# A change to a kernel

A Trainium2 kernel in raw Bass. Each change is traced through the code before it is run; then its result is given, and at the end why.

## The inputs

From the reference program:

~~~python
kernel_name = 'mk_seq_postln_d1_jaxref_r4_8599d7'
~~~

The reference program's inputs, by name, type and shape:

~~~text
L0_attn_x: float32 [8, 1024, 256]
L0_attn_wq: float32 [256, 64]
L0_attn_bq: float32 [64]
L0_attn_wk: float32 [256, 64]
L0_attn_bk: float32 [64]
L0_attn_wv: float32 [256, 64]
L0_attn_bv: float32 [64]
L0_attn_wo: float32 [64, 256]
L0_attn_bo: float32 [256]
L0_ffn_wqkv: float32 [2, 256, 1536]
L0_ffn_q_scale: float32 [2, 64]
L0_ffn_k_scale: float32 [2, 64]
L0_ffn_wo: float32 [2, 512, 256]
L0_ffn_ln_g: float32 [2, 256]
L0_ffn_ln_b: float32 [2, 256]
L0_ffn_w1: float32 [2, 256, 1364]
L0_ffn_b1: float32 [2, 1364]
L0_ffn_w2: float32 [2, 682, 256]
L0_ffn_b2: float32 [2, 256]
~~~

## The kernel

This version passes the check below. Parts that the changes do not touch are left out, as marked.

~~~python
from contextlib import ExitStack
import concourse.bass as bass
from concourse import mybir
ALU = mybir.AluOpType
ACT = mybir.ActivationFunctionType
AX = mybir.AxisListType
F32 = mybir.dt.float32
F32R = mybir.dt.float32r
P = 128
B = 8
S = 1024
NW = S // P
E = 256
KE = E // P
D = 64
H = 8
INNER = H * D
DEPTH = 2
HID = E * 4 * 2 // 3
HF = HID // P
HR = HID - HF * P
W1C = 2 * HF + 1
GR = 64
EPS = 1e-5
NORM_FLOOR = 1e-24
BIG = 3e38
MASK1 = 1e11
MASK2 = 1e24
O_QKV, O_WO = 0, KE * 3 * INNER
O_W1 = O_WO + (INNER // P) * E
O_W2 = O_W1 + KE * W1C * P
NWC = O_W2 + (HF + 1) * E
WCH = DEPTH * NWC // B
TABW = NW * 4 * D
ROWS = S + 1
PB1 = W1C
NPAR = E + 2 * KE + PB1
def post_norm_block(nc, x, wqk, wv, wo0, bqk, bvo, w_all, b2, par, tab_base, tab_scale, masks, cmask, eye, zrow, out):
    x_d = nc.dram_tensor("x_rows", [(DEPTH * B) * ROWS, E], F32).ap()
    mid_d = nc.dram_tensor("mid_rows", [B * ROWS, P], F32).ap()
    wh_d = nc.dram_tensor("w_high", [P, DEPTH * NWC], F32).ap()
    wl_d = nc.dram_tensor("w_low", [P, DEPTH * NWC], F32).ap()
    tab_d = nc.dram_tensor("rope_tables", [P, DEPTH * TABW], F32).ap()
    attention_phase(nc, x, wqk, wv, wo0, bqk, bvo, w_all, tab_base, tab_scale, cmask, eye, zrow,
                    x_d, mid_d, wh_d, wl_d, tab_d)
    layers_phase(nc, b2, par, masks, eye, x_d, mid_d, wh_d, wl_d, tab_d, out)
def need(engine, semaphore, value):
    if not isinstance(value, int) or value > 0:
        engine.wait_ge(semaphore, value)
def three_pass(pe, out, lhs, rhs, start, stop):
    (lh, ll), (rh, rl) = lhs, rhs
    pe.matmul(out, lh, rh, start=start, stop=False)
    pe.matmul(out, lh, rl, start=False, stop=False)
    return pe.matmul(out, ll, rh, start=False, stop=stop)
def attention_phase(nc, x, wqk, wv, wo0, bqk, bvo, w_all, tab_base, tab_scale, cmask, eye, zrow,
                    x_d, mid_d, wh_d, wl_d, tab_d):
    with ExitStack() as ctx:
        def sb(name, shape, dt=F32):
            return ctx.enter_context(nc.sbuf_tensor(name, shape, dt))
        def ps(name, shape):
            return ctx.enter_context(nc.psum_tensor(name, shape, F32))
        def sem(name):
            return ctx.enter_context(nc.semaphore(name))
# ... lines 64 to 97 left out
        py = ps("a_py", [P, 512])
# ... lines 99 to 116 left out
        CONSTS = 16 * (8 + DEPTH)
        def evacs(j):
            return (j + 1 + 3) // 4
        before = [sum(evacs(m) for m in range(j)) for j in range(NW + 1)]
        PER = before[NW]
        @block.sync
        def _(sp):
# ... lines 124 to 136 left out
            def batch(i, parity, more):
                b, nxt = 2 * i + parity, 1 - parity
                if more:
                    need(sp, p_xT, b * (NW // 2))
                    need(sp, s_xbo, b)
                    sp.dma_start(x_nat[:, nxt], x[bass.ds((b + 1) * S, S), :].rearrange("(t p) e -> p t e", p=P))\
                        .then_inc(x_in[nxt], 16)
                need(sp, s_rawl, b)
                sp.dma_start(raw[:], w_all[:, bass.ds(b * WCH, WCH)]).then_inc(raw_in, 16)
                for j in range(NW):
# ... lines 147 to 224 left out
        def _(dve):
# ... lines 226 to 231 left out
            with dve.Fori(0, B // 2) as i:
                for par_ in range(2):
# ... lines 234 to 246 left out
                    def softmax_low(j):
                        nk = j + 1
                        dve.wait_ge(p_s, NW * b + j + 1)
                        dve.memset(took[:, j:j + 1], 0.0)
                        dve.tensor_tensor_reduce(prob[:, j % 2, 0:nk * P], score[j % 2][:, 0:nk * P],
                                                 cm[:, S - nk * P:S], 1.0, BIG, ALU.add, ALU.min,
                                                 low[:, j:j + 1]).then_inc(s_low, 1)
                    def normalise_z(j):
                        dve.wait_ge(s_exp, NW * b + j + 1)
                        dve.reciprocal(rinv[:, j:j + 1], rsum[:, j:j + 1]).then_inc(s_rinv, 1)
                        dve.wait_ge(s_rinv, NW * b + j + 1)
                        dve.wait_ge(p_z, NW * b + j + 1)
                        dve.tensor_scalar(z[:, j % 2, 0:D], pz[:, 0:D], rinv[:, j:j + 1], None, ALU.mult).then_inc(z_done, 1)
                    def turned_z(j):
                        dve.wait_ge(p_zT, NW * b + j + 1)
                        dve.tensor_copy(zT[:, j % 2], py[0:D, 0:P]).then_inc(zT_done, 1)
                    def residual_stats(j):
                        dve.wait_ge(p_y, NW * b + j + 1)
                        dve.wait_ge(s_xbo, b + 1)
                        dve.tensor_tensor(y[:, j % 2], py[:, 0:E], x_bo[:, j], ALU.add).then_inc(y_done, 1)
                        dve.wait_ge(y_done, NW * b + j + 1)
                        dve.bn_stats(stats[:, j], y[:, j % 2])
                        dve.drain()
                        dve.bn_aggr(mv[:, j], stats[:, j]).then_inc(s_mv, 1)
                        dve.wait_ge(s_mv, NW * b + j + 1)
                        dve.tensor_scalar(mv[:, j, 1:2], mv[:, j, 1:2], EPS, None, ALU.add).then_inc(s_ve, 1)
                    def layernorm(j):
                        dve.wait_ge(s_rstd, NW * b + j + 1)
                        dve.wait_ge(x1_out[j % 2], 16 * (NW // 2) * b + 16 * (j // 2))
                        dve.tensor_scalar(x1[:, j % 2], y[:, j % 2], mv[:, j, 0:1], rstd[:, j:j + 1],
                                          ALU.subtract, ALU.mult).then_inc(x1_done, 1)
# ... lines 278 to 325 left out
                    def scores(j):
                        nk = j + 1
                        if j >= 2:
                            pe.wait_ge(s_low, NW * b + j - 1)
                        for c in range(0, nk * P, 512):
                            w = min(512, nk * P - c)
                            ins = pe.matmul(score[j % 2][:, c:c + w], qT[:, j * P:(j + 1) * P], kT[:, c:c + w],
                                            start=True, stop=True)
                        ins.then_inc(p_s, 1)
                    def turn_probs(j):
                        nk = j + 1
                        pe.wait_ge(s_exp, NW * b + j + 1)
                        for n in range(evacs(j)):
                            m = before[j] + n
                            if m >= 2:
                                pe.wait_ge(pT_done, PER * b + m - 1)
                            for c in range(4 * n, min(4 * n + 4, nk)):
                                ins = pe.transpose(turn[m % 2][:, (c - 4 * n) * P:(c - 4 * n + 1) * P],
                                                   prob[:, j % 2, c * P:(c + 1) * P], ident[:])
                            ins.then_inc(p_pT, 1)
                    def values(j):
                        pe.wait_ge(pT_done, PER * b + before[j + 1])
                        if j == 0:
                            pe.wait_ge(v_done, b + 1)
                        else:
                            pe.wait_ge(z_done, NW * b + j)
                        for c in range(j + 1):
                            ins = pe.matmul(pz[:, 0:D], pT[:, j % 2, c, :], v[:, c, :], start=c == 0, stop=c == j)
                        ins.then_inc(p_z, 1)
                    def turn_z(j):
                        pe.wait_ge(z_done, NW * b + j + 1)
                        pe.wait_ge(y_done, NW * b + j)
                        pe.transpose(py[:, 0:P], z[:, j % 2], ident[:]).then_inc(p_zT, 1)
                    def project(j):
                        pe.wait_ge(zT_done, NW * b + j + 1)
                        pe.matmul(py[:, 0:E], zT[:, j % 2], wo_s[:], start=True, stop=True).then_inc(p_y, 1)
# ... lines 362 to 373 left out
class Tile:
    def __init__(self, i, off, layer):
        self.i, self.off, self.layer = i, off, layer
        self.window = off % NW
        self.batch = i + off // NW
        self.first = self.window == 0
    def done(self, per, more=0):
        return per * NW * self.i + per * self.off + more
    def slot(self, ring):
        return self.off % ring
    def uses(self, ring, more=0):
        return NW // ring * self.i + self.off // ring + more
    def is_number(self, n):
        return isinstance(self.i, int) and NW * self.i + self.off == n
TILES = DEPTH * B * NW
LAYER = B * NW
LAG_MAX = 5
class Step:
    def __init__(self, i, w, layer=None):
        self.i, self.w, self.layer = i, w, layer
        self.even = w % 2 == 0
    def tile(self, lag):
        off = self.w - lag
        if isinstance(self.i, int):
            g = NW * self.i + off
            return Tile(self.i, off, g // LAYER) if 0 <= g < TILES else None
        return Tile(self.i, off, self.layer)
def all_steps(engine, step, peel_last=False):
    last = DEPTH * B - (1 if peel_last else 0)
    for w in range(NW):
        step(Step(0, w))
# ... lines 405 to 407 left out
    for w in range(NW):
        step(Step(B, w))
    with engine.Fori(B + 1, last) as i:
        for w in range(NW):
            step(Step(i, w, 1))
    if peel_last:
        for w in range(NW):
            step(Step(last, w))
    for w in range(LAG_MAX):
        step(Step(DEPTH * B, w))
def layers_phase(nc, b2, par, masks, eye, x_d, mid_d, wh_d, wl_d, tab_d, out):
    with ExitStack() as ctx:
        def sb(name, shape, dt=F32):
            return ctx.enter_context(nc.sbuf_tensor(name, shape, dt))
        def ps(name, shape):
            return ctx.enter_context(nc.psum_tensor(name, shape, F32))
        def sem(name):
            return ctx.enter_context(nc.semaphore(name))
# ... lines 426 to 435 left out
        sq = sb("squares", [P, 2 * H, D])
        ss = sb("norms_sq", [P, 2 * H])
        r = sb("inv_norm", [P, 2, 2 * H])
        rt = sb("norm_clipped", [P, 2 * H])
        rope_a, rope_b = sb("rope_cos", [P, 2, H, D]), sb("rope_sin", [P, 2, H, D])
        qn, kn = sb("q_rot", [P, INNER]), sb("k_rot", [P, INNER])
# ... lines 442 to 468 left out
        p_wide = [ps("p_wide0", [P, 512]), ps("p_wide1", [P, 512])]
        p_val = ps("p_values", [P, 512])
        p_mix = ps("p_mixed", [P, 512])
        consts_in = sem("consts_in")
        w_in = {n: sem(f"w_{n}_in") for n in ("qkv", "wo", "w1", "w2")}
        tab_in = sem("tab_in")
        x_in = [sem(f"x_in{n}") for n in range(4)]
        x1_in = [sem(f"x1_in{n}") for n in range(2)]
        mid_out = [sem(f"mid_out{n}") for n in range(2)]
        shifted_in = [sem(f"shifted_in{n}") for n in range(2)]
        x_out = [sem(f"x_out{n}") for n in range(2)]
        out_out = [sem(f"out_out{n}") for n in range(2)]
        pe_qT, pe_kT, pe_xT, pe_oT, pe_hT = (sem(f"pe_{n}_turned") for n in ("q", "k", "x", "o", "h"))
        pe_q, pe_k, pe_v = (sem(f"pe_{n}_product") for n in ("q", "k", "v"))
        pe_s, pe_pT, pe_pv = sem("pe_scores"), sem("pe_p_turned"), sem("pe_values")
        pe_wo, pe_w1, pe_w2 = sem("pe_wo"), sem("pe_w1"), sem("pe_w2")
        act_qT, act_kT, act_xT, act_oT, act_hT = (sem(f"act_{n}T_h") for n in ("q", "k", "x", "o", "h"))
        act_sq = [sem("act_q_squares"), sem("act_k_squares")]
        act_v, act_exp, act_pT = sem("act_v"), sem("act_exp"), sem("act_pT")
        act_gelu, act_gT = sem("act_gelu"), sem("act_gT_h")
        dve_qT, dve_kT, dve_xT, dve_oT, dve_hT = (sem(f"dve_{n}T_l") for n in ("q", "k", "x", "o", "h"))
        dve_least, dve_qr, dve_kr = sem("dve_least"), sem("dve_q_rope"), sem("dve_k_rope")
        dve_ss = [sem("dve_q_norms_sq"), sem("dve_k_norms_sq")]
        dve_rinv, dve_o, dve_mid = sem("dve_rinv"), sem("dve_o"), sem("dve_mid")
        dve_mv, dve_hn, dve_hv = sem("dve_mean_var"), sem("dve_h_norm"), sem("dve_hT")
        dve_gt, dve_gT = sem("dve_gated"), sem("dve_gT_l")
        dve_x, dve_fmv, dve_out = sem("dve_x_new"), sem("dve_f_mean_var"), sem("dve_out")
        pool_half = sem("pool_half")
        pool_ve, pool_rstd, pool_fve, pool_frstd = (sem(f"pool_{n}") for n in ("ve", "rstd", "fve", "frstd"))
        pool_r1, pool_res = sem("pool_residual_part"), sem("pool_residual")
        pool_q, pool_ka, pool_k = (sem(f"pool_{n}") for n in ("q", "k_sum", "k"))
        pool_rt = [sem("pool_q_clip"), sem("pool_k_clip")]
        pool_r = [sem("pool_q_inv_norm"), sem("pool_k_inv_norm")]
        block = ctx.enter_context(nc.Block())
        CONSTS = 16 * (3 + DEPTH)
        w_at = {"qkv": (O_QKV, O_WO), "wo": (O_WO, O_W1), "w1": (O_W1, O_W2), "w2": (O_W2, NWC)}
        def weight(name, chunks):
            a, b = w_at[name]
            return tuple(t[:, a:b].rearrange("p (k n) -> p k n", k=chunks) for t in (wh, wl))
        wqkv, wo, w1, w2 = (weight("qkv", KE), weight("wo", INNER // P), weight("w1", KE), weight("w2", HF + 1))
        def blocks_of(t):
            own = t.slot(2)
            return [own] if t.first else [1 - own, own]
        def key_columns(t):
            own = t.slot(2)
            return slice(own * P, own * P + P) if t.first else slice(0, 2 * P)
        def pair_done(t, per, more=0):
            return per * (NW // 2) * t.i + per * (t.off // 2) + more
        @block.sync
        def _(sp):
            def load_weights(name, layer):
                a, b = w_at[name]
                c = layer * NWC
                sp.dma_start(wh[:, a:b].bitcast(F32), wh_d[:, c + a:c + b]).then_inc(w_in[name], 16)
                sp.dma_start(wl[:, a:b].bitcast(F32), wl_d[:, c + a:c + b]).then_inc(w_in[name], 16)
            def load_tables(layer):
                sp.dma_start(tab[:], tab_d[:, layer * TABW:(layer + 1) * TABW].rearrange(
                    "p (w c d) -> p w c d", w=NW, c=4)).then_inc(tab_in, 16)
            def load_x(t):
                row = t.batch * ROWS + 1 + t.window * P
                n = t.slot(4)
                sp.dma_start(x_sb[:, n, 0:E], x_d[bass.ds(row, P), :]).then_inc(x_in[n], 16)
                sp.dma_start(x_sb[:, n, E:E + P], x_d[bass.ds(row - 1, P), P:E]).then_inc(x_in[n], 16)
# ... lines 532 to 543 left out
            def step(st_):
                if st_.i is not None and isinstance(st_.i, int) and st_.i == B:
                    if st_.w == 0:
                        sp.wait_ge(pe_v, LAYER)
                        load_weights("qkv", 1)
                        sp.wait_ge(dve_qr, LAYER)
                        load_tables(1)
                    if st_.w == 2:
# ... lines 552 to 559 left out
                t = st_.tile(1)
                if t and t.layer == 1:
                    need(sp, pool_res, t.done(1, -1))
                    row = (t.batch - B) * ROWS + 1 + t.window * P
                    sp.dma_start(x1[:, t.slot(2)], x_d[bass.ds(row, P), :]).then_inc(x1_in[t.slot(2)], 16)
                t = st_.tile(3)
                if t:
                    need(sp, mid_out[t.slot(2)], 16 * t.uses(2, 1))
                    prev = Tile(t.i, t.off - 1, t.layer)
                    need(sp, mid_out[prev.slot(2)], 16 * prev.uses(2, 1))
                    row = mid_row(t) - 1
                    sp.dma_start(shifted[:, t.slot(2)], mid_d[bass.ds(row, P), :]).then_inc(shifted_in[t.slot(2)], 16)
                t = st_.tile(5)
# ... lines 573 to 576 left out
                t = st_.tile(2)
# ... lines 578 to 581 left out
                t = st_.tile(-2)
                if t:
                    need(sp, dve_mid, t.done(1, -3))
                    if t.layer == 1:
                        for back in (0, 1):
                            src = Tile(t.i - B, t.off - back, 0)
                            need(sp, x_out[src.slot(2)], 16 * src.uses(2, 1))
                    load_x(t)
                t = st_.tile(5)
# ... lines 591 to 594 left out
            def mid_row(t):
                return (t.batch - t.layer * B) * ROWS + 1 + t.window * P
# ... lines 597 to 602 left out
        def _(pool):
# ... lines 604 to 607 left out
            def step(st_):
                t = st_.tile(5)
# ... lines 610 to 615 left out
                t = st_.tile(3)
                if t:
                    n = t.slot(2)
                    pool.wait_ge(dve_mv, t.done(1, 1))
                    pool.tensor_tensor(ve[:, n:n + 1], mv[:, n, 1:2], eps[:, 0:1], ALU.add).then_inc(pool_ve, 1)
                    pool.wait_ge(pool_ve, t.done(1, 1))
                    pool.tensor_tensor(rstd[:, n:n + 1], ve[:, n:n + 1], half[:, 0:1], ALU.pow).then_inc(pool_rstd, 1)
                t = st_.tile(2)
                if t:
                    pool.wait_ge(dve_mid, t.done(1, 1))
                    need(pool, dve_x, t.done(1, -3))
                    n = t.slot(4)
                    if t.layer == 0:
                        pool.tensor_tensor(res[:, n], mid[:, t.slot(2)], b2_s[:, 0], ALU.add).then_inc(pool_res, 1)
                    else:
                        pool.tensor_tensor(res[:, n], mid[:, t.slot(2)], b2_s[:, 1], ALU.add).then_inc(pool_r1, 1)
                        pool.wait_ge(x1_in[t.slot(2)], 16 * t.uses(2, 1 - LAYER // 2))
                        pool.wait_ge(pool_r1, t.done(1, 1 - LAYER))
                        pool.tensor_tensor(res[:, n], res[:, n], x1[:, t.slot(2)], ALU.add).then_inc(pool_res, 1)
                t = st_.tile(0)
                if t:
                    slot = t.slot(2)
                    def inverse_norms(n):
                        heads = slice(n * H, (n + 1) * H)
                        pool.tensor_scalar(rt[:, heads], ss[:, heads], NORM_FLOOR, None, ALU.max).then_inc(pool_rt[n], 1)
                        pool.wait_ge(pool_rt[n], t.done(1, 1))
                        pool.tensor_tensor(r[:, slot, heads], rt[:, heads], half[:, heads], ALU.pow)\
                            .then_inc(pool_r[n], 1)
                    pool.wait_ge(dve_ss[1], t.done(1, 1))
                    pool.tensor_tensor(rope_a[:, 1], rope_a[:, 1], rope_b[:, 1], ALU.add).then_inc(pool_ka, 1)
                    inverse_norms(1)
                    pool.wait_ge(pool_r[1], t.done(1, 1))
                    pool.wait_ge(pool_ka, t.done(1, 1))
                    need(pool, pe_kT, t.done(1))
                    pool.tensor_tensor(kn[:].rearrange("p (h d) -> p h d", h=H), rope_a[:, 1],
                                       r[:, slot, H:2 * H].unsqueeze(2).to_broadcast([P, H, D]), ALU.mult)\
                        .then_inc(pool_k, 1)
                    pool.wait_ge(dve_ss[0], t.done(1, 1))
                    need(pool, pe_qT, t.done(1))
                    pool.tensor_tensor(qn[:].rearrange("p (h d) -> p h d", h=H), rope_a[:, 0], rope_b[:, 0], ALU.add)\
                        .then_inc(pool_q, 1)
                    inverse_norms(0)
            all_steps(pool, step)
        @block.scalar
        def _(act):
            act.wait_ge(consts_in, CONSTS)
            def step(st_):
                t, u = st_.tile(0), st_.tile(-1)
                def turned_x(u):
                    act.wait_ge(pe_xT, u.done(1, 1))
                    act.activation(xT_h[:], p_mix[:, 0:E].rearrange("p (k t) -> p k t", k=KE), ACT.Copy).then_inc(act_xT, 1)
                if t and t.is_number(0):
                    turned_x(t)
                a = st_.tile(1)
                if a:
                    act.wait_ge(pe_qT, a.done(1, 1))
                    act.activation(qT_h[:], p_turn[0][:].rearrange("p (c t) -> p c t", t=P), ACT.Copy).then_inc(act_qT, 1)
                    act.wait_ge(pe_kT, a.done(1, 1))
                    act.activation(kT_h[:, :, a.slot(2), :], p_turn[1][:].rearrange("p (c t) -> p c t", t=P), ACT.Copy)\
                        .then_inc(act_kT, 1)
                c = st_.tile(2)
                if c:
                    act.wait_ge(pe_oT, c.done(1, 1))
                    act.activation(oT_h[:], p_val[:].rearrange("p (k t) -> p k t", t=P), ACT.Copy).then_inc(act_oT, 1)
                def probabilities(group):
                    cols = key_columns(a)
                    for h in range(4 * group, 4 * group + 4):
                        act.wait_ge(dve_least, a.done(H, h + 1))
                        act.activation(prob[:, h, cols], prob[:, h, cols], ACT.Exp, bias=least[:, h:h + 1],
                                       scale=-1.0, accum_out=rsum[:, h:h + 1]).then_inc(act_exp, 1)
                def squares(n, product):
                    act.wait_ge(product, t.done(1, 1))
                    need(act, dve_ss[n], t.done(1))
                    act.activation(sq[:, n * H:(n + 1) * H], p_wide[1 - n][:].rearrange("p (h d) -> p h d", h=H),
                                   ACT.Square).then_inc(act_sq[n], 1)
                def turned_probs(group):
                    own = blocks_of(a)
                    for n in range(2):
                        act.wait_ge(pe_pT, a.done(4, 2 * group + n + 1))
                        src = p_turn[n][:].rearrange("p (h b t) -> p h b t", h=2, b=2)
                        act.activation(pT[:, group, 2 * n:2 * n + 2, own[0] if a.first else slice(0, 2), :],
                                       src[:, :, own[0] if a.first else slice(0, 2), :], ACT.Copy).then_inc(act_pT, 1)
                if a:
                    probabilities(0)
                if t:
                    squares(1, pe_k)
                if a:
                    probabilities(1)
                    turned_probs(0)
                if t:
                    squares(0, pe_q)
                if a:
                    turned_probs(1)
                f = st_.tile(4)
                if st_.even and f:
                    act.wait_ge(dve_hv, pair_done(f, 1, 1))
                    act.activation(hT_h[:], hv[:], ACT.Copy).then_inc(act_hT, 1)
                if t:
                    act.wait_ge(pe_v, t.done(1, 1))
                    act.activation(v[:, t.slot(4)], p_wide[0][:], ACT.Copy).then_inc(act_v, 1)
                if u and not (st_.even and f):
                    turned_x(u)
                if st_.even and f:
                    def gate(n):
                        act.wait_ge(pe_w1, pair_done(f, HF + 1, n + 1))
                        need(act, dve_gt, pair_done(f, HF + 1, n - 1))
                        bank = p_wide[(n + 1) % 2]
                        col = 2 * KE + HF + n
                        if n < HF:
                            act.activation(gel[:, n % 2], bank[:, 2 * P:4 * P], ACT.Gelu,
                                           bias=par_s[:, f.layer, col:col + 1]).then_inc(act_gelu, 1)
                        else:
                            act.activation(gel[0:HR, n % 2], bank[GR:GR + HR, 0:2 * P], ACT.Gelu,
                                           bias=par_s[GR:GR + HR, f.layer, col:col + 1]).then_inc(act_gelu, 1)
                    def high(n):
                        rows = P if n < HF else HR
                        act.wait_ge(dve_gt, pair_done(f, HF + 1, n + 1))
                        act.activation(gT_h[0:rows, n], gt[0:rows, n % 3], ACT.Copy).then_inc(act_gT, 1)
                    gate(0)
# ... lines 735 to 742 left out
        def _(dve):
            dve.wait_ge(consts_in, CONSTS)
            def step(st_):
                a, t, c, g, e = (st_.tile(n) for n in (1, 0, 2, 3, 5))
                u, f = st_.tile(-1), st_.tile(4)
                def turned_x(u):
                    dve.wait_ge(act_xT, u.done(1, 1))
                    dve.tensor_tensor(xT_l[:], p_mix[:, 0:E].rearrange("p (k t) -> p k t", k=KE),
                                      xT_h[:].bitcast(F32), ALU.subtract).then_inc(dve_xT, 1)
# ... lines 752 to 764 left out
                if e:
# ... lines 766 to 768 left out
                    if e.layer == 0:
                        need(dve, x_out[n], 16 * e.uses(2))
                    elif e.is_number(LAYER) or e.is_number(LAYER + 1):
                        dve.wait_ge(x_out[n], 16 * LAYER // 2)
# ... lines 773 to 778 left out
                    dve.wait_ge(shifted_in[n], 16 * g.uses(2, 1))
                    dve.bn_stats(st[:, n, 0], mid[:, n, 0:P])
                    dve.bn_stats(st[:, n, 1], shifted[:, n])
                final = e and e.layer == 1
                if g or final:
                    dve.drain()
                if g:
                    dve.bn_aggr(mv[:, g.slot(2)], st[:, g.slot(2)]).then_inc(dve_mv, 1)
                if final:
                    dve.bn_aggr(fmv[:, e.slot(2)], fst[:, e.slot(2)]).then_inc(dve_fmv, 1)
                def least_of(group):
                    cols = key_columns(a)
                    dve.wait_ge(pe_s, a.done(2, group + 1))
                    if group == 0:
                        dve.wait_ge(pool_r[0], a.done(1, 1))
                    at = 2 * a.slot(2) + group
                    dve.memset(took[:, at:at + 1], 0.0)
                    for h in range(4 * group, 4 * group + 4):
                        c0 = h % 4 // 2 * 2 * P
                        dve.tensor_tensor_reduce(prob[:, h, cols], p_score[h % 2][:, c0 + cols.start:c0 + cols.stop],
                                                 mask[:, a.slot(2), cols], r[:, a.slot(2), h:h + 1], BIG,
                                                 ALU.add, ALU.min, least[:, h:h + 1]).then_inc(dve_least, 1)
                def rotary(n, raised, last):
                    dve.wait_ge(act_sq[n], t.done(1, 1))
                    need(dve, last, t.done(1))
                    if n == 1 and (t.is_number(0) or t.is_number(LAYER)):
                        dve.wait_ge(tab_in, 16 * (t.layer + 1))
                    bank = p_wide[1 - n]
                    src = bank[:].rearrange("p (h s d) -> p h s d", h=H, s=2)
                    table = tab[:, t.window].rearrange("p c (s d) -> p c s d", s=2)
                    dve.tensor_tensor(rope_a[:, n], bank[:].rearrange("p (h d) -> p h d", h=H),
                                      tab[:, t.window, 2 * n].unsqueeze(1).to_broadcast([P, H, D]), ALU.mult)
                    dst = rope_b[:, n].rearrange("p h (s d) -> p h s d", s=2)
                    for s in range(2):
                        ins = dve.tensor_tensor(dst[:, :, s], src[:, :, 1 - s],
                                                table[:, 2 * n + 1, s].unsqueeze(1).to_broadcast([P, H, D // 2]),
                                                ALU.mult)
                    ins.then_inc(raised, 1)
                    need(dve, pool_r[n], t.done(1))
                    dve.tensor_reduce(ss[:, n * H:(n + 1) * H], sq[:, n * H:(n + 1) * H], AX.X, ALU.add)\
                        .then_inc(dve_ss[n], 1)
                def values(group):
                    if group == 0:
                        dve.wait_ge(act_exp, a.done(H, H))
                        dve.reciprocal(rinv[:], rsum[:]).then_inc(dve_rinv, 1)
                        dve.wait_ge(dve_rinv, a.done(1, 1))
                        need(dve, pe_oT, a.done(1))
                    dve.wait_ge(pe_pv, a.done(2, group + 1))
                    dve.tensor_tensor(o[:, group * 256:(group + 1) * 256].rearrange("p (h d) -> p h d", h=4),
                                      p_val[:, 0:256].rearrange("p (h d) -> p h d", h=4),
                                      rinv[:, 4 * group:4 * group + 4].unsqueeze(2).to_broadcast([P, 4, D]),
                                      ALU.mult).then_inc(dve_o, 1)
                if a:
                    least_of(0)
                if g:
                    n = g.slot(2)
                    dve.wait_ge(pool_rstd, g.done(1, 1))
                    need(dve, pe_hT, g.uses(2))
                    dve.tensor_scalar(hn[:, n, 0:P], mid[:, n, 0:P], mv[:, n, 0:1], rstd[:, n:n + 1],
                                      ALU.subtract, ALU.mult)
                    dve.tensor_scalar(hn[:, n, P:E], shifted[:, n], mv[:, n, 0:1], rstd[:, n:n + 1],
                                      ALU.subtract, ALU.mult).then_inc(dve_hn, 1)
                if e and e.layer == 1:
                    n = e.slot(2)
                    dve.wait_ge(pool_frstd, e.done(1, 1 - LAYER))
                    need(dve, out_out[n], 16 * e.uses(2, -LAYER // 2))
                    dve.tensor_scalar(fo[:, n], xf[:, n], fmv[:, n, 0:1], frstd[:, n:n + 1],
                                      ALU.subtract, ALU.mult).then_inc(dve_out, 1)
                if a:
                    least_of(1)
                if c:
                    n = c.slot(2)
                    dve.wait_ge(pe_wo, c.done(1, 1))
                    need(dve, mid_out[n], 16 * c.uses(2))
                    need(dve, pool_res, c.done(1, -1))
                    dve.tensor_tensor(mid[:, n], p_mix[:, 0:E], x_sb[:, c.slot(4), 0:E], ALU.add).then_inc(dve_mid, 1)
                if t:
                    rotary(1, dve_kr, pool_k)
                    rotary(0, dve_qr, pool_q)
                if a:
                    values(0)
                if st_.even and f:
                    dve.wait_ge(pe_hT, pair_done(f, 1, 1))
                    for k in range(KE):
                        ins = dve.tensor_scalar(hv[:, k], p_mix[:, k * 2 * P:(k + 1) * 2 * P],
                                                par_s[:, f.layer, k:k + 1], par_s[:, f.layer, KE + k:KE + k + 1],
                                                ALU.mult, ALU.add)
                    ins.then_inc(dve_hv, 1)
                    dve.wait_ge(act_hT, pair_done(f, 1, 1))
                    dve.tensor_tensor(hT_l[:], hv[:], hT_h[:].bitcast(F32), ALU.subtract).then_inc(dve_hT, 1)
                elif u:
                    turned_x(u)
                if a:
                    values(1)
                if st_.even and f:
                    def gated(n):
                        rows = P if n < HF else HR
                        col = 2 * KE + (n if n < HF else 2 * HF)
                        dve.wait_ge(act_gelu, pair_done(f, HF + 1, n + 1))
                        need(dve, act_gT, pair_done(f, HF + 1, n - 2))
                        need(dve, dve_gT, pair_done(f, HF + 1, n - 2))
                        dve.scalar_tensor_tensor(gt[0:rows, n % 3], p_wide[(n + 1) % 2][0:rows, 0:2 * P],
                                                 par_s[0:rows, f.layer, col:col + 1], gel[0:rows, n % 2],
                                                 ALU.add, ALU.mult).then_inc(dve_gt, 1)
                    def low(n):
                        rows = P if n < HF else HR
                        dve.wait_ge(act_gT, pair_done(f, HF + 1, n + 1))
                        dve.tensor_tensor(gT_l[0:rows, n], gt[0:rows, n % 3], gT_h[0:rows, n].bitcast(F32),
                                          ALU.subtract).then_inc(dve_gT, 1)
                    gated(0)
                    for n in range(1, HF + 1):
# ... lines 890 to 896 left out
        def _(pe):
            pe.wait_ge(consts_in, CONSTS)
            def step(st_):
                a, t, c, e = (st_.tile(n) for n in (1, 0, 2, 5))
                f = st_.tile(4) if st_.even else None
                u = st_.tile(-1)
                last_mid, last_pair = st_.tile(3), st_.tile(5)
                def mixed_bank_free():
                    if last_mid:
                        pe.wait_ge(dve_mid, last_mid.done(1, 1))
                    elif st_.tile(6):
                        pe.wait_ge(dve_x, st_.tile(6).done(1, 1))
                    if not st_.even and last_pair:
                        pe.wait_ge(dve_hv, pair_done(last_pair, 1, 1))
                def arrived(name, tile):
                    if tile.is_number(0) or tile.is_number(LAYER):
                        pe.wait_ge(w_in[name], 32 * (tile.layer + 1))
                def turn_qk():
                    need(pe, act_pT, a.done(4))
                    for n, (src, ready, raised) in enumerate(((qn, pool_q, pe_qT), (kn, pool_k, pe_kT))):
                        pe.wait_ge(ready, a.done(1, 1))
                        for m in range(H // 2):
                            ins = pe.transpose(p_turn[n][:, m * P:(m + 1) * P], src[:, m * P:(m + 1) * P], ident[:])
                        ins.then_inc(raised, 1)
                def scores(group):
                    if group == 0:
                        pe.wait_ge(dve_qT, a.done(1, 1))
                        pe.wait_ge(dve_kT, a.done(1, 1))
                        need(pe, dve_least, a.done(H))
                    else:
                        pe.wait_ge(dve_least, a.done(H, 4))
                    cols = key_columns(a)
                    for h in range(4 * group, 4 * group + 4):
                        rows, m, c0 = slice(h % 2 * D, (h % 2 + 1) * D), h // 2, h % 4 // 2 * 2 * P
                        kh, kl = (x_[rows, m].rearrange("p b t -> p (b t)")[:, cols] for x_ in (kT_h, kT_l))
                        ins = three_pass(pe, p_score[h % 2][:, c0 + cols.start:c0 + cols.stop],
                                         (qT_h[rows, m], qT_l[rows, m]), (kh, kl), True, True)
                    ins.then_inc(pe_s, 1)
                def turn_probs(group):
                    for n in range(2):
                        pe.wait_ge(act_exp, a.done(H, 4 * group + 2 * n + 2))
                        if group == 1:
                            pe.wait_ge(act_pT, a.done(4, n + 1))
                        for hh in range(2):
                            h = 4 * group + 2 * n + hh
                            for b in blocks_of(a):
                                ins = pe.transpose(p_turn[n][:, (2 * hh + b) * P:(2 * hh + b + 1) * P],
                                                   prob[:, h, b * P:(b + 1) * P], ident[:])
                        ins.then_inc(pe_pT, 1)
                def values(group):
                    if group == 0:
                        pe.wait_ge(act_v, a.done(1, 1))
                        if c:
                            pe.wait_ge(dve_oT, c.done(1, 1))
                    else:
                        pe.wait_ge(dve_o, a.done(2, 1))
                    pe.wait_ge(act_pT, a.done(4, 2 * group + 2))
                    blocks = blocks_of(a)
                    for hh in range(4):
                        h = 4 * group + hh
                        for b in blocks:
                            slot = a.slot(4) if b == a.slot(2) else (a.off - 1) % 4
                            ins = pe.matmul(p_val[:, hh * D:(hh + 1) * D], pT[:, group, hh, b],
                                            v[:, slot, h * D:(h + 1) * D], start=b == blocks[0], stop=b == blocks[-1])
                    ins.then_inc(pe_pv, 1)
                def project(n, bank, raised):
                    for k in range(KE):
                        cols = slice(n * INNER, (n + 1) * INNER)
                        ins = three_pass(pe, bank[:], (xT_h[:, k], xT_l[:, k]), (wqkv[0][:, k, cols], wqkv[1][:, k, cols]),
                                         k == 0, k == KE - 1)
                    ins.then_inc(raised, 1)
                def turn_x(u):
                    n = u.slot(4)
                    pe.wait_ge(x_in[n], 32 * u.uses(4, 1))
                    for k in range(KE):
                        ins = pe.transpose(p_mix[:, k * P:(k + 1) * P], x_sb[:, n, k * E:k * E + P], ident[:])
                    ins.then_inc(pe_xT, 1)
                if t and t.is_number(0):
                    turn_x(t)
                if a:
                    turn_qk()
                if c:
                    pe.wait_ge(dve_o, c.done(2, 2))
                    for m in range(INNER // P):
                        ins = pe.transpose(p_val[:, m * P:(m + 1) * P], o[:, m * P:(m + 1) * P], ident[:])
                    ins.then_inc(pe_oT, 1)
                if e:
                    if t:
                        pe.wait_ge(dve_xT, t.done(1, 1))
                    else:
                        mixed_bank_free()
                    arrived("w2", e)
                    pair = Tile(e.i, e.off - e.slot(2), e.layer)
                    pe.wait_ge(dve_gT, pair_done(pair, HF + 1, HF + 1))
                    c0 = e.slot(2) * P
                    for n in range(HF + 1):
                        rows = P if n < HF else HR
                        ins = three_pass(pe, p_mix[:, 0:E], (gT_h[0:rows, n, c0:c0 + P], gT_l[0:rows, n, c0:c0 + P]),
                                         (w2[0][0:rows, n], w2[1][0:rows, n]), n == 0, n == HF)
                    ins.then_inc(pe_w2, 1)
                if a:
                    scores(0)
                if t:
                    if not e:
                        pe.wait_ge(dve_xT, t.done(1, 1))
                    need(pe, act_v, t.done(1))
                    if not st_.even and last_pair:
                        pe.wait_ge(dve_gt, pair_done(last_pair, HF + 1, HF + 1))
                    arrived("qkv", t)
                    project(1, p_wide[0], pe_k)
                if c:
                    if e:
                        pe.wait_ge(dve_x, e.done(1, 1))
                    pe.wait_ge(dve_oT, c.done(1, 1))
                    arrived("wo", c)
                    for m in range(INNER // P):
                        ins = three_pass(pe, p_mix[:, 0:E], (oT_h[:, m], oT_l[:, m]), (wo[0][:, m], wo[1][:, m]),
                                         m == 0, m == INNER // P - 1)
                    ins.then_inc(pe_wo, 1)
                if a:
                    scores(1)
                    turn_probs(0)
                if t:
                    need(pe, dve_qr, t.done(1))
                    project(0, p_wide[1], pe_q)
                if f:
                    if c:
                        pe.wait_ge(dve_mid, c.done(1, 1))
                    elif e:
                        pe.wait_ge(dve_x, e.done(1, 1))
                    pe.wait_ge(dve_hn, f.done(1, 2))
                    for k in range(KE):
                        for m in range(2):
                            ins = pe.transpose(p_mix[:, (2 * k + m) * P:(2 * k + m + 1) * P],
                                               hn[:, m, k * P:(k + 1) * P], ident[:])
                    ins.then_inc(pe_hT, 1)
                if a:
                    values(0)
                    turn_probs(1)
                if t:
                    pe.wait_ge(dve_kr, t.done(1, 1))
                    project(2, p_wide[0], pe_v)
                if u and not f:
                    if c:
                        pe.wait_ge(dve_mid, c.done(1, 1))
                    elif t:
                        pe.wait_ge(dve_xT, t.done(1, 1))
                    turn_x(u)
                if a:
                    values(1)
                if f:
                    pe.wait_ge(dve_hT, pair_done(f, 1, 1))
                    arrived("w1", f)
                    for n in range(HF + 1):
                        if n == 0 and t:
                            pe.wait_ge(dve_qr, t.done(1, 1))
                        elif n == 1 and t:
                            pe.wait_ge(act_v, t.done(1, 1))
                        elif n >= 2:
                            pe.wait_ge(dve_gt, pair_done(f, HF + 1, n - 1))
                        bank = p_wide[(n + 1) % 2]
                        parts = [(n, 0, P), (HF + n, 2 * P, P)] if n < HF else [(2 * HF, 0, GR + HR)]
                        for chunk, at, width in parts:
                            for k in range(KE):
                                cols = slice(chunk * P, chunk * P + width)
                                ins = three_pass(pe, bank[0:width, at:at + 2 * P],
                                                 (w1[0][:, k, cols], w1[1][:, k, cols]), (hT_h[:, k], hT_l[:, k]),
                                                 k == 0, k == KE - 1)
                        ins.then_inc(pe_w1, 1)
                        if u and n == 1:
                            pe.wait_ge(dve_hv, pair_done(f, 1, 1))
                            turn_x(u)
            all_steps(pe, step, peel_last=True)
def kernel(**inputs):
    import numpy as np
    import concourse.bacc as bacc
    from concourse.bass_utils import run_bass_kernel_spmd
    a = {n.removeprefix("L0_"): np.asarray(v) for n, v in inputs.items()}
    def chunks(w, width=None):
        rows = -(-w.shape[0] // P) * P
        full = np.zeros((rows, w.shape[1]), w.dtype)
        full[:w.shape[0]] = w
        return full.reshape(rows // P, P, w.shape[1]).transpose(1, 0, 2)
    def by_chunk(w):
        tail = np.zeros(w.shape[:-1] + (P,), w.dtype)
        tail[..., 0:HR] = w[..., HF * P:HID]
        tail[..., GR:GR + HR] = w[..., HID + HF * P:]
        return np.concatenate([w[..., 0:HF * P], w[..., HID:HID + HF * P], tail], axis=-1)
# ... lines 1085 to 1098 left out
    angle = np.tile((pos[:, None] * inv_freq[None, :]).astype(f), (1, 2)).astype(np.float64)
    base = ((half_idx + f(0.4 * D)) / f(1.4 * D)).astype(f).astype(np.float64)
    power = ((pos - S // 2) / f(P // 2)).astype(np.float64)
    decay = np.tile(base[None, :] ** power[:, None], (1, 2))
# ... lines 1103 to 1105 left out
    tab_base = tab_base.astype(f).reshape(NW, P, 4 * D).transpose(1, 0, 2)
    i, j = np.arange(P)[:, None], np.arange(P)[None, :]
    own, prev = np.where(j > i, f(MASK2), f(0)), np.where(j < i, f(MASK2), f(0))
    masks = np.stack([np.concatenate([own, prev], 1), np.concatenate([prev, own], 1)], axis=1)
    cmask = np.zeros((P, S), f)
    cmask[:, S - P:] = np.where(j > i, f(MASK1), f(0))
    arrays = {
# ... lines 1113 to 1115 left out
        "wo0": a["attn_wo"],
        "bqk": np.concatenate([a["attn_bq"], a["attn_bk"]])[:, None],
        "bvo": np.concatenate([a["attn_bv"], a["attn_bo"]]),
        "w_all": w_all,
# ... lines 1120 to 1130 left out
    t = {n[3:]: nc.dram_tensor(n, v.shape, F32, kind="ExternalInput").ap() for n, v in arrays.items()}
    out = nc.dram_tensor("out_rows", (B * S, E), F32, kind="ExternalOutput").ap()
# ... lines 1133 to 1136 left out
~~~

## The check

Each version is built for the chip and then run in the instruction-level simulator with its race detector on. The run must end, and the outputs must be finite and agree with the reference within bounds. A version can fail by a data race, a semaphore race, a deadlock, NaN or inf, wrong values, a read of memory that it has not written, or a refusal by the build. The simulator fills memory that was never written with NaN and refuses most reads of bytes that still belong to an earlier tile. The race detector takes semaphore waits and drains, with what follows from them, as order. Queue order serves between TensorE's matmuls and transposes, except in the row-tile case below; on another engine it does not order a compute instruction's write after an earlier compute instruction's read, whatever the distance. It also counts as data races, when nothing orders them, two engines on one PSUM bank and 32-partition quadrant, reads included; two matmuls from different row tiles of one tiling mode into one bank and quadrant; and two Pool instructions in which different Q7 cores both read or both write the same 16 partitions, the cores being counted from each operand's start partition. A wait on an engine's compute instruction covers its earlier compute instructions. Most reads of SBUF or PSUM bytes last written under another tensor's name are refused, padding included.

## Change 1, to the kernel above

~~~diff
--- before.py
+++ after.py
@@ -489,6 +489,7 @@
         dve_qT, dve_kT, dve_xT, dve_oT, dve_hT = (sem(f"dve_{n}T_l") for n in ("q", "k", "x", "o", "h"))
         dve_least, dve_qr, dve_kr = sem("dve_least"), sem("dve_q_rope"), sem("dve_k_rope")
         dve_ss = [sem("dve_q_norms_sq"), sem("dve_k_norms_sq")]
+        dve_rt = [sem("dve_q_clip"), sem("dve_k_clip")]
         dve_rinv, dve_o, dve_mid = sem("dve_rinv"), sem("dve_o"), sem("dve_mid")
         dve_mv, dve_hn, dve_hv = sem("dve_mean_var"), sem("dve_h_norm"), sem("dve_hT")
         dve_gt, dve_gT = sem("dve_gated"), sem("dve_gT_l")
@@ -497,7 +498,6 @@
         pool_ve, pool_rstd, pool_fve, pool_frstd = (sem(f"pool_{n}") for n in ("ve", "rstd", "fve", "frstd"))
         pool_r1, pool_res = sem("pool_residual_part"), sem("pool_residual")
         pool_q, pool_ka, pool_k = (sem(f"pool_{n}") for n in ("q", "k_sum", "k"))
-        pool_rt = [sem("pool_q_clip"), sem("pool_k_clip")]
         pool_r = [sem("pool_q_inv_norm"), sem("pool_k_inv_norm")]
         block = ctx.enter_context(nc.Block())
         CONSTS = 16 * (3 + DEPTH)
@@ -637,11 +637,10 @@
                     slot = t.slot(2)
                     def inverse_norms(n):
                         heads = slice(n * H, (n + 1) * H)
-                        pool.tensor_scalar(rt[:, heads], ss[:, heads], NORM_FLOOR, None, ALU.max).then_inc(pool_rt[n], 1)
-                        pool.wait_ge(pool_rt[n], t.done(1, 1))
+                        pool.wait_ge(dve_rt[n], t.done(1, 1))
                         pool.tensor_tensor(r[:, slot, heads], rt[:, heads], half[:, heads], ALU.pow)\
                             .then_inc(pool_r[n], 1)
-                    pool.wait_ge(dve_ss[1], t.done(1, 1))
+                    pool.wait_ge(dve_kr, t.done(1, 1))
                     pool.tensor_tensor(rope_a[:, 1], rope_a[:, 1], rope_b[:, 1], ALU.add).then_inc(pool_ka, 1)
                     inverse_norms(1)
                     pool.wait_ge(pool_r[1], t.done(1, 1))
@@ -650,7 +649,7 @@
                     pool.tensor_tensor(kn[:].rearrange("p (h d) -> p h d", h=H), rope_a[:, 1],
                                        r[:, slot, H:2 * H].unsqueeze(2).to_broadcast([P, H, D]), ALU.mult)\
                         .then_inc(pool_k, 1)
-                    pool.wait_ge(dve_ss[0], t.done(1, 1))
+                    pool.wait_ge(dve_qr, t.done(1, 1))
                     need(pool, pe_qT, t.done(1))
                     pool.tensor_tensor(qn[:].rearrange("p (h d) -> p h d", h=H), rope_a[:, 0], rope_b[:, 0], ALU.add)\
                         .then_inc(pool_q, 1)
@@ -700,8 +699,8 @@
                 if t:
                     squares(1, pe_k)
                 if a:
+                    turned_probs(0)
                     probabilities(1)
-                    turned_probs(0)
                 if t:
                     squares(0, pe_q)
                 if a:
@@ -798,8 +797,8 @@
                         dve.tensor_tensor_reduce(prob[:, h, cols], p_score[h % 2][:, c0 + cols.start:c0 + cols.stop],
                                                  mask[:, a.slot(2), cols], r[:, a.slot(2), h:h + 1], BIG,
                                                  ALU.add, ALU.min, least[:, h:h + 1]).then_inc(dve_least, 1)
-                def rotary(n, raised, last):
-                    dve.wait_ge(act_sq[n], t.done(1, 1))
+                def rotary(n, product, raised, last):
+                    dve.wait_ge(product, t.done(1, 1))
                     need(dve, last, t.done(1))
                     if n == 1 and (t.is_number(0) or t.is_number(LAYER)):
                         dve.wait_ge(tab_in, 16 * (t.layer + 1))
@@ -814,9 +813,14 @@
                                                 table[:, 2 * n + 1, s].unsqueeze(1).to_broadcast([P, H, D // 2]),
                                                 ALU.mult)
                     ins.then_inc(raised, 1)
+                def squared_norms(n):
+                    dve.wait_ge(act_sq[n], t.done(1, 1))
                     need(dve, pool_r[n], t.done(1))
                     dve.tensor_reduce(ss[:, n * H:(n + 1) * H], sq[:, n * H:(n + 1) * H], AX.X, ALU.add)\
                         .then_inc(dve_ss[n], 1)
+                    dve.wait_ge(dve_ss[n], t.done(1, 1))
+                    dve.tensor_scalar(rt[:, n * H:(n + 1) * H], ss[:, n * H:(n + 1) * H], NORM_FLOOR, None, ALU.max)\
+                        .then_inc(dve_rt[n], 1)
                 def values(group):
                     if group == 0:
                         dve.wait_ge(act_exp, a.done(H, H))
@@ -853,10 +857,13 @@
                     need(dve, pool_res, c.done(1, -1))
                     dve.tensor_tensor(mid[:, n], p_mix[:, 0:E], x_sb[:, c.slot(4), 0:E], ALU.add).then_inc(dve_mid, 1)
                 if t:
-                    rotary(1, dve_kr, pool_k)
-                    rotary(0, dve_qr, pool_q)
+                    rotary(1, pe_k, dve_kr, pool_k)
+                    squared_norms(1)
+                    rotary(0, pe_q, dve_qr, pool_q)
                 if a:
                     values(0)
+                if t:
+                    squared_norms(0)
                 if st_.even and f:
                     dve.wait_ge(pe_hT, pair_done(f, 1, 1))
                     for k in range(KE):
@@ -987,10 +994,12 @@
                         mixed_bank_free()
                     arrived("w2", e)
                     pair = Tile(e.i, e.off - e.slot(2), e.layer)
-                    pe.wait_ge(dve_gT, pair_done(pair, HF + 1, HF + 1))
+                    pe.wait_ge(dve_gT, pair_done(pair, HF + 1, HF))
                     c0 = e.slot(2) * P
                     for n in range(HF + 1):
                         rows = P if n < HF else HR
+                        if n == HF:
+                            pe.wait_ge(dve_gT, pair_done(pair, HF + 1, HF + 1))
                         ins = three_pass(pe, p_mix[:, 0:E], (gT_h[0:rows, n, c0:c0 + P], gT_l[0:rows, n, c0:c0 + P]),
                                          (w2[0][0:rows, n], w2[1][0:rows, n]), n == 0, n == HF)
                     ins.then_inc(pe_w2, 1)
@@ -1018,6 +1027,7 @@
                     turn_probs(0)
                 if t:
                     need(pe, dve_qr, t.done(1))
+                    need(pe, act_sq[0], t.done(1))
                     project(0, p_wide[1], pe_q)
                 if f:
                     if c:
@@ -1035,6 +1045,7 @@
                     turn_probs(1)
                 if t:
                     pe.wait_ge(dve_kr, t.done(1, 1))
+                    pe.wait_ge(act_sq[1], t.done(1, 1))
                     project(2, p_wide[0], pe_v)
                 if u and not f:
                     if c:
@@ -1050,6 +1061,7 @@
                     for n in range(HF + 1):
                         if n == 0 and t:
                             pe.wait_ge(dve_qr, t.done(1, 1))
+                            pe.wait_ge(act_sq[0], t.done(1, 1))
                         elif n == 1 and t:
                             pe.wait_ge(act_v, t.done(1, 1))
                         elif n >= 2:
~~~

### Trace

**1. The hunks, in order.**
- Semaphores: `dve_rt[0..1]` added, `pool_rt` removed.
- Pool `inverse_norms`: the clip into `rt` leaves GpSimd, and `pow` waits on `dve_rt[n]`. The rope adds wait on `dve_kr` and `dve_qr` instead of `dve_ss`.
- ScalarE: `turned_probs(0)` moves ahead of `probabilities(1)`.
- VectorE `rotary`: the first wait becomes `product` (`pe_k` or `pe_q`) instead of `act_sq[n]`. It reads PSUM `p_wide[1 - n]`.
- VectorE `squared_norms(n)`: holds the `act_sq[n]` wait, the reduce into `ss` and the clip into `rt`.
- VectorE order: `rotary(1)`, `squared_norms(1)`, `rotary(0)`, `values(0)`, `squared_norms(0)`.
- TensorE w2: the `dve_gT` wait is split into HF and HF + 1.
- TensorE: three new `act_sq` waits before writes to `p_wide`.

The lines that would show more of `all_steps`, `batch`, `kernel` and `step` are partly left out; nothing below rests on them.

**2. Who reads `p_wide[0]` after the k product?**
TensorE runs `project(1, p_wide[0], pe_k)` and raises `pe_k`. `p_wide[0]` is `[P, 512]` fp32, 2048 bytes per partition: one whole bank, all four quadrants.

ScalarE `squares(1, pe_k)` has:
- `act.wait_ge(product, t.done(1, 1))`
- `need(act, dve_ss[n], t.done(1))`
- the Square reading `p_wide[1 - n][:]`, which is `p_wide[0]`.

VectorE `rotary(1, pe_k, ...)` has:
- `dve.wait_ge(product, t.done(1, 1))`
- `need(dve, last, t.done(1))`
- three `tensor_tensor` reads of `bank = p_wide[0]`.

In the passing version `dve.wait_ge(act_sq[n], t.done(1, 1))` put these VectorE reads after the Square. That wait now stands in `squared_norms(1)`, which is issued after `rotary(1)`. Does another line order the two readers?

**3. First trip, `Step(0, 0)`.**
`t` is tile 0, and `a`, `c`, `g`, `e`, `f` are None because their index is negative. `t.done(1, 1)` = 1 and `t.done(1)` = 0, so every `need` at 0 emits nothing.

ScalarE: `turned_x(t)`, then wait `pe_k >= 1`, then the Square on `p_wide[0]`.

VectorE: the low part of `xT`, then in `rotary(1)` wait `pe_k >= 1` and wait `tab_in >= 16`, then the reads of `p_wide[0]`.

Could `tab_in` carry the order? It is raised by `load_tables`, a DMA from `tab_d`. The printed waits before it (`pe_v`, `dve_qr`) belong to layer 1 and name no `act_sq`.

Could an earlier VectorE wait on ScalarE carry it? `act_xT >= 1` covers the Copy issued before the Square, not the Square.

Could the Square be behind VectorE instead? Its only VectorE wait is `dve_ss[1] >= 0`, which is skipped.

Both readers are therefore released by the same increment, `pe_k` = 1, with nothing between them. The Trainium skill, "PSUM — Partial Sum Buffer", states that two different engines on one bank and quadrant at once raise a collision error, a ScalarE read against a VectorE read included, at the same or disjoint columns. The check counts this pair as a data race.

**4. The same for `p_wide[1]`, and later trips.**
At tile 0, `squares(0, pe_q)` and `rotary(0, pe_q, ...)` both wait for `pe_q >= 1`. VectorE has by then waited `act_sq[1] >= 1`, which covers the k Square only; the q Square is issued later on ScalarE. That is a second unordered pair.

Middle trip, tile 20 (i = 2, off = 4): both k readers wait `pe_k >= 21`. ScalarE also waits `dve_ss[1] >= 20`, and VectorE `pool_k >= 20`. Both counts belong to tile 19. `least_of(0)` waits `pool_r[0] >= 20`, which follows `act_sq[0]` = 20, again tile 19.

Last tile, 127: `pe_k >= 128`, with the side waits at 127. The gap is present on every tile.

**5. Does a deadlock come earlier?**
At step 0 the chain runs as follows. `pe_k` 1 releases the Square (`act_sq[1]` 1) and `rotary(1)` (`dve_kr` 1). `squared_norms(1)` gives `dve_ss[1]` 1 and `dve_rt[1]` 1. TensorE `project(0)` skips both `need`s and raises `pe_q`. `project(2)` needs `dve_kr >= 1` and `act_sq[1] >= 1`, both already raised.

From step 1, ScalarE runs `probabilities(0)`, `squares(1)`, `turned_probs(0)`, `probabilities(1)`, `squares(0)`. `turned_probs(0)` needs `pe_pT`, from `turn_probs(0)`. That needs `act_exp` up to 4 and sits behind `scores(1)`, which needs `dve_least` 4. None of these needs `probabilities(1)`.

VectorE `values(0)` needs `act_exp` 8 and `pe_pv` 1. TensorE `values(0)` needs `act_pT` 2, from `turned_probs(0)`. `squared_norms(0)` needs `act_sq[0]`, which needs `pe_q` and the previous tile's `dve_ss[0]`. Each wait points at an instruction issued earlier in the chain, so the printed lines form no cycle.

**6. The clip on VectorE.**
The operands `rt` and `ss` are SBUF `[P, 8]` slices starting at partition 0, with an immediate scalar, which is legal for `tensor_scalar`.
- Read of `ss` after the reduce: `dve.wait_ge(dve_ss[n], t.done(1, 1))`.
- Write of `rt` after GpSimd's previous `pow` read: `need(dve, pool_r[n], t.done(1))`.
- Next write of `ss` after the clip's read: `pool_r[n]` at tile k follows `dve_rt[n]` at tile k, so the same `need` covers it.
- First read of `rt`: `pool.wait_ge(dve_rt[n], ...)` follows VectorE's write.
- Rewrite of `sq` by ScalarE: `need(act, dve_ss[n], t.done(1))` is unchanged.

All five accesses have their wait.

**7. GpSimd rope adds.**
`raised` is attached to the last of the three rotary instructions, and by the check's rule a wait on it covers the earlier two. So `dve_kr >= k + 1` covers `rope_a[:, 1]` and `rope_b[:, 1]`, and `dve_qr` covers index 0. VectorE's next overwrite is held by `need(dve, last, t.done(1))`.

Is `r[:, slot, 0:H]` overwritten before `least_of` of tile k − 2 has read it? The `pow` waits `dve_rt[0]` of tile k, raised by a VectorE instruction issued after those reads, which covers them.

**8. TensorE overwrites of `p_wide`.**
- `project(2)` onto `p_wide[0]` waits for both readers, `dve_kr` and `act_sq[1]`.
- `project(0)` waits `dve_qr` and `act_sq[0]` of the previous tile.
- w1 at n = 0 writes `p_wide[1]` behind `dve_qr` and `act_sq[0]` of the current tile.

The writer is ordered against both readers. None of these waits orders the readers against each other.

**9. The split w2 wait.**
HID = 2048 // 3 = 682, HF = 5, HR = 42, so `dve_gT` rises 6 per pair. For pair 0, `dve_gT >= 5` covers `low(0..4)`, which wait `act_gT` for `gT_h`. Chunk 5 waits `dve_gT >= 6`. The first wait no longer covers `low(5)`, but chunks 0 to 4 read only `gT[:, 0..4]`. The loop calling `low` is partly left out.

**10. Weighing.**
Steps 5 to 9 close on printed waits. Steps 3 and 4 do not: ScalarE's Square and VectorE's rotary multiplies read the full bank `p_wide[0]` with no order between them from tile 0, and `p_wide[1]` follows in the same step. The missing order does not depend on the schedule, and it is met before any cycle or wrong value could arise. The forecast is a data race, a PSUM bank conflict on `p_wide[0]` between ScalarE and VectorE.

Verdict before the run: it fails with a data race (chance of passing: 3 in 100).

### Result

The version failed with a data race.

~~~text
PsumBankConflict: PSUM bank conflict (core 0): DVE READ(p_wide0) and the earlier Activation READ(p_wide0) both use PSUM bank 4, partitions 0-31, and nothing orders them: the earlier instruction is Activation instruction #220 and engine DVE is only synchronized with Activation instructions through #219.
Prior Instruction I-3921 : ACT Activation wait:S[pe_k_product]>=1 out=[dt.float32@squares_set+512:[[1024, 128], [1, 512]]] in=[dt.float32@p_wide0_set:[[512, 128], [1, 512]], 0, 1, 0] func=ActivationFunctionType.Square  update:S[act_k_squares]++1
Current Instruction I-6723 : DVE TensorTensor wait:S[tab_in]>=16 out=[dt.float32@rope_cos_set+512:[[1024, 128], [1, 512]]] in=[dt.float32@p_wide0_set:[[512, 128], [1, 512]], dt.float32@rope_tab_set+128:[[2048, 128], [0, 8], [1, 64]]] op=AluOpType.mult 
~~~

## Trying a fix

Step 3 found this fault. ScalarE #220, I-3921, is its k Square; VectorE I-6723 is the first `rotary(1)` multiply, synchronized only through #219. Both read `p_wide0`, bank 4. Step 4 adds `p_wide1`. Waiting for `act_sq[n]` before each rotary cures both and keeps the moved clip and reduce.

~~~diff
--- before.py
+++ after.py
@@ -798,6 +798,6 @@
                                                  mask[:, a.slot(2), cols], r[:, a.slot(2), h:h + 1], BIG,
                                                  ALU.add, ALU.min, least[:, h:h + 1]).then_inc(dve_least, 1)
-                def rotary(n, product, raised, last):
-                    dve.wait_ge(product, t.done(1, 1))
+                def rotary(n, raised, last):
+                    dve.wait_ge(act_sq[n], t.done(1, 1))
                     need(dve, last, t.done(1))
                     if n == 1 and (t.is_number(0) or t.is_number(LAYER)):
@@ -858,7 +858,7 @@
                     dve.tensor_tensor(mid[:, n], p_mix[:, 0:E], x_sb[:, c.slot(4), 0:E], ALU.add).then_inc(dve_mid, 1)
                 if t:
-                    rotary(1, pe_k, dve_kr, pool_k)
+                    rotary(1, dve_kr, pool_k)
                     squared_norms(1)
-                    rotary(0, pe_q, dve_qr, pool_q)
+                    rotary(0, dve_qr, pool_q)
                 if a:
                     values(0)
~~~

Each Square waits for its product, so `act_sq[n]` orders rotary after both the matmul and ScalarE's read, in both banks. The new risk is a cycle: `rotary(0)` now waits for `squares(0)`, behind `turned_probs(0)` and `probabilities(1)`. These need `least_of(1)` and `turn_probs(0)`, not `values(0)`, and `project(0)` needs only the previous tile's readers. No cycle follows from the printed lines. A hidden fault in the moved clip or left-out lines remains possible but unlikely. Chance of passing: 93 in 100.

The patched version passed the check.

The patched version passed, which confirms that `act_sq[n]` orders the readers of both `p_wide` banks, and the check found no other fault; it was not run on a chip. The patch cures the fault and gives up the multiplies' freedom to start before the Square; VectorE's `values(0)`, queued behind `rotary(0)`, now also stands behind the q Square. The second `act_sq[n]` wait, in `squared_norms`, is redundant. "`project(0)` needs only the previous tile's readers" holds for its own two waits; in TensorE's queue it also follows `turn_probs(0)`.

## Why change 1 failed

The deciding rule comes from the message and from the Trainium skill, "PSUM — Partial Sum Buffer": two engines may not use one bank and 32-partition quadrant at once, reads included. Before the change, `act_sq[n]` at the head of `rotary` kept them apart. A chip would be harmed when the reads overlap: that page reports status 1004 and mostly wrong data for colliding readers. This kernel on a chip: not run.

The trace in hindsight. Steps 3 and 4 decided it, and both hold. The second pair of step 4, on `p_wide[1]`, was not reported because the run stopped first; the patched version does not have it, since `rotary(0)` waits for `act_sq[0]` again. The patched version keeps the clip on VectorE, the new GpSimd waits, the ScalarE order and the split w2 wait, so its pass bears out the conclusions of steps 6, 7 and 9 for these lines together, with none tested alone. The finding of step 5, no cycle, was not tested on the failing version, which stopped on tile 0; the pass shows it for the patched order. Step 9 rested on the partly left-out loop calling `low`; steps 3 and 5 passed over left-out VectorE and sync lines. The sentence of step 1 that nothing rests on the left-out lines of `step` was therefore false, though the message bears out step 3.

To carry over. When a wait is moved so that two engines that read the same PSUM bank and 32-partition quadrant both wait only on the producing matmul, check that something still orders the two readers against each other, directly or through other waits. Waits added on TensorE protect the next write, not the pair of reads.
